# Reordering the next image's projection jobs and re-dividing the fill counts across the cluster and MLP phases

A Trainium2 kernel in Tile, reviewed for correctness before it was run.

## The reference

~~~python
import numpy as np
import jax
import jax.numpy as jnp
def _softmax(x, axis=-1):
    return jax.nn.softmax(x, axis=axis)
def _gelu(x):
    return jax.nn.gelu(x, approximate=True)
def _silu(x):
    return jax.nn.silu(x)
def _sigmoid(x):
    return jax.nn.sigmoid(x)
def _layernorm(x, axis=-1, eps=1e-5):
    m = jnp.mean(x, axis=axis, keepdims=True)
    v = jnp.var(x, axis=axis, keepdims=True)
    return (x - m) / jnp.sqrt(v + eps)
def _scatter_add(tgt, idx, src, axis=0):
    return tgt.at[idx].add(src)
def _segment_sum(src, seg, n):
    return jax.ops.segment_sum(src, seg, n)
kernel_name = 'mk_conv_seq_d2_conv_nchw256_6d8f5b'
def setup_inputs(seed: int = 0):
    np.random.seed(seed)
    _w = jnp.asarray
    def _rec_inputs():
        import jax
        import jax.numpy as jnp
        _gk = jax.random.key(seed)
        x = -0.0002928 + 1 * jax.random.normal(jax.random.fold_in(_gk, 1), (4, 256, 64, 64), jnp.float32)
        return x
    x = _rec_inputs()
    def _L0_conv_setup():
        import jax, jax.numpy as jnp
        import numpy as np
        C = 256
        CQK = C // 8
        key = jax.random.key(seed)
        ks = jax.random.split(key, 8)
        x = jax.random.normal(ks[0], (4, C, 64, 64), dtype=jnp.float32)
        wq = jax.random.normal(ks[1], (CQK, C), dtype=jnp.float32) * (1.0 / np.sqrt(C))
        bq = jnp.zeros((CQK,), dtype=jnp.float32)
        wk = jax.random.normal(ks[2], (CQK, C), dtype=jnp.float32) * (1.0 / np.sqrt(C))
        bk = jnp.zeros((CQK,), dtype=jnp.float32)
        wv = jax.random.normal(ks[3], (C, C), dtype=jnp.float32) * (1.0 / np.sqrt(C))
        bv = jnp.zeros((C,), dtype=jnp.float32)
        gamma = jax.random.normal(ks[4], (1,), dtype=jnp.float32) * 0.1
        return {'x': x, 'wq': wq, 'bq': bq, 'wk': wk, 'bk': bk, 'wv': wv, 'bv': bv, 'gamma': gamma}
    _L0_conv_all = _L0_conv_setup()
    _L0_conv_in = {k: v for k, v in _L0_conv_all.items() if k in ('wq', 'bq', 'wk', 'bk', 'wv', 'bv', 'gamma', )}
    del _L0_conv_all
    def _L1_conv_setup():
        import jax, jax.numpy as jnp
        import numpy as np
        HEADS, HEAD_DIM = (4, 24)
        FOLD, PROP = (2, 2)
        GN_EPS = 1e-05
        BN_EPS = 0.001
        B, C, H, W = (16, 256, 64, 64)
        OUT = 256
        ED = HEADS * HEAD_DIM
        def conv1x1(x, w, b=None):
            y = jnp.einsum('oc,bchw->bohw', w, x)
            return y if b is None else y + b[None, :, None, None]
        def group_norm(x, g, b):
            m = x.mean(axis=(1, 2, 3), keepdims=True)
            v = x.var(axis=(1, 2, 3), keepdims=True)
            return (x - m) * jax.lax.rsqrt(v + GN_EPS) * g[None, :, None, None] + b[None, :, None, None]
        def batch_norm(x, g, b, m, v):
            s = (g * jax.lax.rsqrt(v + BN_EPS))[None, :, None, None]
            return (x - m[None, :, None, None]) * s + b[None, :, None, None]
        def pool(t):
            b, c, h, w = t.shape
            return t.reshape(b, c, PROP, h // PROP, PROP, w // PROP).mean(axis=(3, 5))
        def cluster(x, f_w, f_b, v_w, v_b, proj_w, proj_b, alpha, beta):
            Bb, Cc, Hh, Ww = x.shape
            feat = conv1x1(x, f_w, f_b)
            val = conv1x1(x, v_w, v_b)
            def split(t):
                t = t.reshape(Bb * HEADS, HEAD_DIM, FOLD, Hh // FOLD, FOLD, Ww // FOLD)
                return t.transpose(0, 2, 4, 1, 3, 5).reshape(-1, HEAD_DIM, Hh // FOLD, Ww // FOLD)
            xf, vf = (split(feat), split(val))
            b, c, h, w = xf.shape
            cen = pool(xf).reshape(b, c, -1).transpose(0, 2, 1)
            v_cen = pool(vf).reshape(b, c, -1).transpose(0, 2, 1)
            pts = xf.reshape(b, c, -1).transpose(0, 2, 1)
            v2 = vf.reshape(b, c, -1).transpose(0, 2, 1)
            cn = cen * jax.lax.rsqrt((cen * cen).sum(-1, keepdims=True) + 1e-12)
            pn = pts * jax.lax.rsqrt((pts * pts).sum(-1, keepdims=True) + 1e-12)
            sim = jax.nn.sigmoid(beta + alpha * jnp.einsum('bmc,bnc->bmn', cn, pn))
            mask = jax.nn.one_hot(jnp.argmax(sim, axis=1), sim.shape[1], axis=1, dtype=sim.dtype)
            sim = sim * mask
            agg = (jnp.einsum('bmn,bnc->bmc', sim, v2) + v_cen) / (mask.sum(-1, keepdims=True) + 1.0)
            out = jnp.einsum('bmn,bmc->bnc', sim, agg)
            out = out.transpose(0, 2, 1).reshape(b, c, h, w)
            out = out.reshape(Bb * HEADS, FOLD, FOLD, c, h, w).transpose(0, 3, 1, 4, 2, 5).reshape(Bb, ED, Hh, Ww)
            return conv1x1(out, proj_w, proj_b)
        def _forward(x, gn1_w, gn1_b, f_w, f_b, v_w, v_b, proj_w, proj_b, sim_alpha, sim_beta, ls1, gn2_w, gn2_b, mlp_w1, mlp_b1, mlp_w2, mlp_b2, ls2, dw_w, dw_g, dw_b, dw_m, dw_v, pw_w, pw_g, pw_b, pw_m, pw_v):
            y = x + ls1[None, :, None, None] * cluster(group_norm(x, gn1_w, gn1_b), f_w, f_b, v_w, v_b, proj_w, proj_b, sim_alpha, sim_beta)
            hdn = conv1x1(group_norm(y, gn2_w, gn2_b), mlp_w1, mlp_b1)
            hdn = conv1x1(jax.nn.gelu(hdn), mlp_w2, mlp_b2)
            y = y + ls2[None, :, None, None] * hdn
            z = jax.nn.relu(batch_norm(y * dw_w[None, :, None, None], dw_g, dw_b, dw_m, dw_v))
            z = jax.nn.relu(batch_norm(conv1x1(z, pw_w), pw_g, pw_b, pw_m, pw_v))
            return z
        key = jax.random.key(seed)
        ks = jax.random.split(key, 8)
        r = lambda k, s: jax.random.normal(k, s, jnp.float32) * 0.02
        return dict(x=jax.random.normal(ks[0], (B, C, H, W), jnp.float32), gn1_w=jnp.ones((C,)), gn1_b=jnp.zeros((C,)), f_w=r(ks[1], (ED, C)), f_b=jnp.zeros((ED,)), v_w=r(ks[2], (ED, C)), v_b=jnp.zeros((ED,)), proj_w=r(ks[3], (C, ED)), proj_b=jnp.zeros((C,)), sim_alpha=jnp.ones(()), sim_beta=jnp.zeros(()), ls1=jnp.full((C,), 1e-05), gn2_w=jnp.ones((C,)), gn2_b=jnp.zeros((C,)), mlp_w1=r(ks[4], (4 * C, C)), mlp_b1=jnp.zeros((4 * C,)), mlp_w2=r(ks[5], (C, 4 * C)), mlp_b2=jnp.zeros((C,)), ls2=jnp.full((C,), 1e-05), dw_w=r(ks[6], (C,)), dw_g=jnp.ones((C,)), dw_b=jnp.zeros((C,)), dw_m=jnp.zeros((C,)), dw_v=jnp.ones((C,)), pw_w=r(ks[7], (OUT, C)), pw_g=jnp.ones((OUT,)), pw_b=jnp.zeros((OUT,)), pw_m=jnp.zeros((OUT,)), pw_v=jnp.ones((OUT,)))
    _L1_conv_all = _L1_conv_setup()
    _L1_conv_in = {k: v for k, v in _L1_conv_all.items() if k in ('gn1_w', 'gn1_b', 'f_w', 'f_b', 'v_w', 'v_b', 'proj_w', 'proj_b', 'sim_alpha', 'sim_beta', 'ls1', 'gn2_w', 'gn2_b', 'mlp_w1', 'mlp_b1', 'mlp_w2', 'mlp_b2', 'ls2', 'dw_w', 'dw_g', 'dw_b', 'dw_m', 'dw_v', 'pw_w', 'pw_g', 'pw_b', 'pw_m', 'pw_v', )}
    del _L1_conv_all
    return {
        "x": x,
        "L0_conv_wq": _L0_conv_in["wq"],
        "L0_conv_bq": _L0_conv_in["bq"],
        "L0_conv_wk": _L0_conv_in["wk"],
        "L0_conv_bk": _L0_conv_in["bk"],
        "L0_conv_wv": _L0_conv_in["wv"],
        "L0_conv_bv": _L0_conv_in["bv"],
        "L0_conv_gamma": _L0_conv_in["gamma"],
        "L1_conv_gn1_w": _L1_conv_in["gn1_w"],
        "L1_conv_gn1_b": _L1_conv_in["gn1_b"],
        "L1_conv_f_w": _L1_conv_in["f_w"],
        "L1_conv_f_b": _L1_conv_in["f_b"],
        "L1_conv_v_w": _L1_conv_in["v_w"],
        "L1_conv_v_b": _L1_conv_in["v_b"],
        "L1_conv_proj_w": _L1_conv_in["proj_w"],
        "L1_conv_proj_b": _L1_conv_in["proj_b"],
        "L1_conv_sim_alpha": _L1_conv_in["sim_alpha"],
        "L1_conv_sim_beta": _L1_conv_in["sim_beta"],
        "L1_conv_ls1": _L1_conv_in["ls1"],
        "L1_conv_gn2_w": _L1_conv_in["gn2_w"],
        "L1_conv_gn2_b": _L1_conv_in["gn2_b"],
        "L1_conv_mlp_w1": _L1_conv_in["mlp_w1"],
        "L1_conv_mlp_b1": _L1_conv_in["mlp_b1"],
        "L1_conv_mlp_w2": _L1_conv_in["mlp_w2"],
        "L1_conv_mlp_b2": _L1_conv_in["mlp_b2"],
        "L1_conv_ls2": _L1_conv_in["ls2"],
        "L1_conv_dw_w": _L1_conv_in["dw_w"],
        "L1_conv_dw_g": _L1_conv_in["dw_g"],
        "L1_conv_dw_b": _L1_conv_in["dw_b"],
        "L1_conv_dw_m": _L1_conv_in["dw_m"],
        "L1_conv_dw_v": _L1_conv_in["dw_v"],
        "L1_conv_pw_w": _L1_conv_in["pw_w"],
        "L1_conv_pw_g": _L1_conv_in["pw_g"],
        "L1_conv_pw_b": _L1_conv_in["pw_b"],
        "L1_conv_pw_m": _L1_conv_in["pw_m"],
        "L1_conv_pw_v": _L1_conv_in["pw_v"],
    }
def reference(x, L0_conv_wq, L0_conv_bq, L0_conv_wk, L0_conv_bk, L0_conv_wv, L0_conv_bv, L0_conv_gamma, L1_conv_gn1_w, L1_conv_gn1_b, L1_conv_f_w, L1_conv_f_b, L1_conv_v_w, L1_conv_v_b, L1_conv_proj_w, L1_conv_proj_b, L1_conv_sim_alpha, L1_conv_sim_beta, L1_conv_ls1, L1_conv_gn2_w, L1_conv_gn2_b, L1_conv_mlp_w1, L1_conv_mlp_b1, L1_conv_mlp_w2, L1_conv_mlp_b2, L1_conv_ls2, L1_conv_dw_w, L1_conv_dw_g, L1_conv_dw_b, L1_conv_dw_m, L1_conv_dw_v, L1_conv_pw_w, L1_conv_pw_g, L1_conv_pw_b, L1_conv_pw_m, L1_conv_pw_v):
    import jax
    import jax.numpy as jnp
    def _L0_conv_ref(x, wq, bq, wk, bk, wv, bv, gamma):
        import jax, jax.numpy as jnp
        import numpy as np
        C = 256
        CQK = C // 8
        B, Cc, H, W = x.shape
        N = H * W
        xf = x.reshape(B, Cc, N)
        q = jnp.einsum('oc,bcn->bno', wq, xf) + bq
        k = jnp.einsum('oc,bcn->bon', wk, xf) + bk[None, :, None]
        attn = jax.nn.softmax(jnp.einsum('bnd,bdm->bnm', q, k), axis=-1)
        v = jnp.einsum('oc,bcn->bon', wv, xf) + bv[None, :, None]
        out = jnp.einsum('bcn,bmn->bcm', v, attn).reshape(B, Cc, H, W)
        return gamma[0] * out + x
    def _L1_conv_ref(x, gn1_w, gn1_b, f_w, f_b, v_w, v_b, proj_w, proj_b, sim_alpha, sim_beta, ls1, gn2_w, gn2_b, mlp_w1, mlp_b1, mlp_w2, mlp_b2, ls2, dw_w, dw_g, dw_b, dw_m, dw_v, pw_w, pw_g, pw_b, pw_m, pw_v):
        import jax, jax.numpy as jnp
        import numpy as np
        HEADS, HEAD_DIM = (4, 24)
        FOLD, PROP = (2, 2)
        GN_EPS = 1e-05
        BN_EPS = 0.001
        B, C, H, W = (16, 256, 64, 64)
        OUT = 256
        ED = HEADS * HEAD_DIM
        def conv1x1(x, w, b=None):
            y = jnp.einsum('oc,bchw->bohw', w, x)
            return y if b is None else y + b[None, :, None, None]
        def group_norm(x, g, b):
            m = x.mean(axis=(1, 2, 3), keepdims=True)
            v = x.var(axis=(1, 2, 3), keepdims=True)
            return (x - m) * jax.lax.rsqrt(v + GN_EPS) * g[None, :, None, None] + b[None, :, None, None]
        def batch_norm(x, g, b, m, v):
            s = (g * jax.lax.rsqrt(v + BN_EPS))[None, :, None, None]
            return (x - m[None, :, None, None]) * s + b[None, :, None, None]
        def pool(t):
            b, c, h, w = t.shape
            return t.reshape(b, c, PROP, h // PROP, PROP, w // PROP).mean(axis=(3, 5))
        def cluster(x, f_w, f_b, v_w, v_b, proj_w, proj_b, alpha, beta):
            Bb, Cc, Hh, Ww = x.shape
            feat = conv1x1(x, f_w, f_b)
            val = conv1x1(x, v_w, v_b)
            def split(t):
                t = t.reshape(Bb * HEADS, HEAD_DIM, FOLD, Hh // FOLD, FOLD, Ww // FOLD)
                return t.transpose(0, 2, 4, 1, 3, 5).reshape(-1, HEAD_DIM, Hh // FOLD, Ww // FOLD)
            xf, vf = (split(feat), split(val))
            b, c, h, w = xf.shape
            cen = pool(xf).reshape(b, c, -1).transpose(0, 2, 1)
            v_cen = pool(vf).reshape(b, c, -1).transpose(0, 2, 1)
            pts = xf.reshape(b, c, -1).transpose(0, 2, 1)
            v2 = vf.reshape(b, c, -1).transpose(0, 2, 1)
            cn = cen * jax.lax.rsqrt((cen * cen).sum(-1, keepdims=True) + 1e-12)
            pn = pts * jax.lax.rsqrt((pts * pts).sum(-1, keepdims=True) + 1e-12)
            sim = jax.nn.sigmoid(beta + alpha * jnp.einsum('bmc,bnc->bmn', cn, pn))
            mask = jax.nn.one_hot(jnp.argmax(sim, axis=1), sim.shape[1], axis=1, dtype=sim.dtype)
            sim = sim * mask
            agg = (jnp.einsum('bmn,bnc->bmc', sim, v2) + v_cen) / (mask.sum(-1, keepdims=True) + 1.0)
            out = jnp.einsum('bmn,bmc->bnc', sim, agg)
            out = out.transpose(0, 2, 1).reshape(b, c, h, w)
            out = out.reshape(Bb * HEADS, FOLD, FOLD, c, h, w).transpose(0, 3, 1, 4, 2, 5).reshape(Bb, ED, Hh, Ww)
            return conv1x1(out, proj_w, proj_b)
        def _forward(x, gn1_w, gn1_b, f_w, f_b, v_w, v_b, proj_w, proj_b, sim_alpha, sim_beta, ls1, gn2_w, gn2_b, mlp_w1, mlp_b1, mlp_w2, mlp_b2, ls2, dw_w, dw_g, dw_b, dw_m, dw_v, pw_w, pw_g, pw_b, pw_m, pw_v):
            y = x + ls1[None, :, None, None] * cluster(group_norm(x, gn1_w, gn1_b), f_w, f_b, v_w, v_b, proj_w, proj_b, sim_alpha, sim_beta)
            hdn = conv1x1(group_norm(y, gn2_w, gn2_b), mlp_w1, mlp_b1)
            hdn = conv1x1(jax.nn.gelu(hdn), mlp_w2, mlp_b2)
            y = y + ls2[None, :, None, None] * hdn
            z = jax.nn.relu(batch_norm(y * dw_w[None, :, None, None], dw_g, dw_b, dw_m, dw_v))
            z = jax.nn.relu(batch_norm(conv1x1(z, pw_w), pw_g, pw_b, pw_m, pw_v))
            return z
        return _forward(x, gn1_w, gn1_b, f_w, f_b, v_w, v_b, proj_w, proj_b, sim_alpha, sim_beta, ls1, gn2_w, gn2_b, mlp_w1, mlp_b1, mlp_w2, mlp_b2, ls2, dw_w, dw_g, dw_b, dw_m, dw_v, pw_w, pw_g, pw_b, pw_m, pw_v)
    def _gn(v, G=32, eps=1e-5):
        B_, C_, H_, W_ = v.shape
        g = v.reshape(B_, G, C_ // G, H_, W_)
        m = jnp.mean(g, axis=(2, 3, 4), keepdims=True)
        s = jnp.var(g, axis=(2, 3, 4), keepdims=True)
        return ((g - m) / jnp.sqrt(s + eps)).reshape(v.shape)
    def _ln_c(v, eps=1e-6):
        m = jnp.mean(v, axis=1, keepdims=True)
        s = jnp.var(v, axis=1, keepdims=True)
        return (v - m) / jnp.sqrt(s + eps)
    def _ln_t(v, eps=1e-5):
        m = jnp.mean(v, axis=-1, keepdims=True)
        s = jnp.var(v, axis=-1, keepdims=True)
        return (v - m) / jnp.sqrt(s + eps)
    def _to_tokens(v):
        B_, C_, H_, W_ = v.shape
        return v.reshape(B_, C_, H_ * W_).transpose(0, 2, 1)
    def _from_tokens(t, like):
        B_, C_, H_, W_ = like.shape
        return t.transpose(0, 2, 1).reshape(B_, C_, H_, W_)
    x = _L0_conv_ref(x, L0_conv_wq, L0_conv_bq, L0_conv_wk, L0_conv_bk, L0_conv_wv, L0_conv_bv, L0_conv_gamma)
    x = _L1_conv_ref(x, L1_conv_gn1_w, L1_conv_gn1_b, L1_conv_f_w, L1_conv_f_b, L1_conv_v_w, L1_conv_v_b, L1_conv_proj_w, L1_conv_proj_b, L1_conv_sim_alpha, L1_conv_sim_beta, L1_conv_ls1, L1_conv_gn2_w, L1_conv_gn2_b, L1_conv_mlp_w1, L1_conv_mlp_b1, L1_conv_mlp_w2, L1_conv_mlp_b2, L1_conv_ls2, L1_conv_dw_w, L1_conv_dw_g, L1_conv_dw_b, L1_conv_dw_m, L1_conv_dw_v, L1_conv_pw_w, L1_conv_pw_g, L1_conv_pw_b, L1_conv_pw_m, L1_conv_pw_v)
    return x
~~~

## The kernel before

This version passed the check below.

Parts that the change does not touch are left out, as marked.

~~~python
from contextlib import ExitStack
import concourse.bass as bass
import concourse.tile as tile
from concourse import mybir
from concourse.masks import make_identity
from concourse._compat import with_exitstack
F32 = mybir.dt.float32
F32R = mybir.dt.float32r
AF = mybir.ActivationFunctionType
ALU = mybir.AluOpType
AX = mybir.AxisListType
P = 128
B, C, H, W = 4, 256, 64, 64
N = H * W
KC = C // P
NB = 512
NBLK = N // NB
XT = 1024
D = 32
HEADS, HD = 4, 24
ED = HEADS * HD
HID = 4 * C
GN_EPS = 1e-5
BN_EPS = 1e-3
L2_EPS = 1e-12
RG, GRP = 4, N // NB
LEAD, SLOTS = 11, 10
SEVEN = 7
QW = NB // 2
B21, B11, B12, B22 = range(4)
PAIR = slice(B11, B12 + 1), slice(B21, B22 + 1, 3)
PC = [
# ... lines 33 to 35 left out
PV = {"b1": 0, "f_b": 8, "bq": 9, "bk": 10, "alpha": 11, "beta": 12, "gamma": 13}
NPV = 14
K_H4, K_H64, K_BD, K_POOL = 0, 4, 68, 164
NK = 676
# ... lines 40 to 57 left out
):
    nc = tc.nc
    PSUM = bass.MemoryType.PSUM
    const = ctx.enter_context(tc.tile_pool(name="const", bufs=1))
    big = ctx.enter_context(tc.tile_pool(name="big", bufs=1))
    spool = ctx.enter_context(tc.tile_pool(name="spool", bufs=3 + SLOTS))
    swap = ctx.enter_context(tc.tile_pool(name="swap", bufs=1))
    work = ctx.enter_context(tc.tile_pool(name="work", bufs=2))
    small = ctx.enter_context(tc.tile_pool(name="small", bufs=2))
    ps_s = ctx.enter_context(tc.tile_pool(name="ps_s", bufs=2, space=PSUM))
    ps_a = ctx.enter_context(tc.tile_pool(name="ps_a", bufs=1, space=PSUM))
    ps_m = ctx.enter_context(tc.tile_pool(name="ps_m", bufs=2, space=PSUM))
    dram = ctx.enter_context(tc.tile_pool(name="dram", bufs=2, space=bass.MemoryType.DRAM))
    def everywhere(dst, rows, name):
        d = dram.tile([NB], F32, tag="row", name=f"row_{name}")
        nc.sync.dma_start(out=d.rearrange("(a b) -> a b", b=D), in_=rows)
        nc.sync.dma_start(out=dst, in_=d.partition_broadcast(P))
    def load_x(b, t, dma=nc.sync):
        xb = x[b].rearrange("(k p) h w -> p k (h w)", p=P)
        xt = spool.tile([P, KC, XT], F32, tag="s", name=f"x_{b}_{t}")
# ... lines 78 to 80 left out
    probe = const.tile([P, 1], F32, name="probe")
    nc.gpsimd.memset(probe, 1.0)
    behind = []
    def loaded(name, ap, shape):
        t = const.tile(shape, F32, name=name)
# ... lines 86 to 88 left out
    wqk_s = const.tile([P, KC, 2, D], F32, name="wqk_s")
    for k in range(KC):
        nc.scalar.dma_start(out=wqk_s[:, k], in_=wqk[k * P : (k + 1) * P, :, :D])
    wv_s = const.tile([P, KC, C], F32, name="wv_s")
    nc.sync.dma_start(out=wv_s, in_=wv.rearrange("(k p) m -> p k m", p=P))
    bqk_s = const.tile([P, 2], F32, name="bqk_s")
# ... lines 95 to 102 left out
    pc_s = const.tile([P, KC, len(PC)], F32, name="pc_s")
    nc.gpsimd.dma_start(out=pc_s, in_=pc.rearrange("(k p) n -> p k n", p=P))
    h64 = loaded("h64", consts[:, K_H64:K_BD], [P, 64])
    pool_w = const.tile([P, 8, 32], F32, name="pool_w")
# ... lines 107 to 114 left out
    def load_mix(b):
        own_w["mix"] = swap.tile([P, KC, 2, 2 * ED + 32], F32, tag="mix", name=f"mix_{b}")
# ... lines 117 to 121 left out
    fvb = const.tile([P, 2 * ED], F32, name="fvb")
    wproj_s = const.tile([ED + 1, C], F32, name="wproj_s")
# ... lines 124 to 140 left out
    ident = const.tile([P, P], F32, name="ident")
    make_identity(nc, ident)
    ones = const.tile([P, P], F32, name="ones")
    nc.gpsimd.memset(ones, 1.0)
    avg = const.tile([P, P], F32, name="avg")
    nc.gpsimd.memset(avg, 1.0 / P)
    left = const.tile([P, P], F32, name="left")
    nc.vector.tensor_tensor(left, ident, avg, ALU.subtract)
    rank = const.tile([P, 4], F32, name="rank")
# ... lines 150 to 162 left out
    dw_d = const.tile([P, KC], F32, name="dw_d")
    dw_e = const.tile([P, KC], F32, name="dw_e")
    pw_s = const.tile([P, KC], F32, name="pw_s")
    pw_e = const.tile([P, KC], F32, name="pw_e")
    lsb1 = const.tile([P, KC], F32, name="lsb1")
    ab = const.tile([P, 2], F32, name="ab")
    wf_t = const.tile([ED, C], F32, name="wf_t")
    fb_w = pv_s[:ED, PV["f_b"] : PV["f_b"] + 1].to_broadcast([ED, P])
    def load_mlp(b):
        w1_s = own_w["w1"] = swap.tile([P, KC, HID], F32, tag="w1", name=f"w1_{b}")
        w2_s = own_w["w2"] = swap.tile([P, HID // P, C], F32, tag="w2", name=f"w2_{b}")
# ... lines 174 to 200 left out
    def wf():
        tps = ps_m.tile([P, NB], F32, tag="m", name="wf_p")
# ... lines 203 to 209 left out
    gab = const.tile([P, 2 * KC], F32, name="gab")
    def table(f):
        nc.scalar.activation(probe, probe, f)
    def group_norm(b, which, stats, fill, between=lambda: None, meanwhile=lambda: None):
        nm = f"{which}_{b}"
        mv = small.tile([P, 2], F32, tag="mv", name=f"mv_{nm}")
        nc.vector.bn_aggr(mv, stats.rearrange("p i s -> p (i s)"))
        ps1 = ps_a.tile([P, NB], F32, tag="a0", name=f"gnm_{nm}")
        nc.tensor.matmul(ps1[:, 0:1], left, mv[:, 0:1], start=True, stop=True)
        nc.tensor.matmul(ps1[:, 1:2], avg, mv[:, 0:1], start=True, stop=True)
        fill(1)
        dv = small.tile([P, 2], F32, tag="dv", name=f"dv_{nm}")
        nc.vector.tensor_copy(dv, ps1[:, 0:2])
# ... lines 223 to 227 left out
        ps2 = ps_a.tile([P, NB], F32, tag="a1", name=f"gnv_{nm}")
        nc.tensor.matmul(ps2[:, 0:1], avg, mv[:, 1:2], start=True, stop=True)
        rstd = small.tile([P, 1], F32, tag="rstd", name=f"rstd_{nm}")
        rsqrt(rstd, ps2[:, 0:1], GN_EPS, meanwhile)
        fill(3 if which == "gn1" else 2)
        ga = small.tile([P, KC], F32, tag="ga", name=f"ga_{nm}")
        gb = small.tile([P, KC], F32, tag="gb", name=f"gb_{nm}")
# ... lines 235 to 242 left out
    def attention(b, xs, ys):
        own = {}
        stats = small.tile([P, 2 * NBLK, 6], F32, tag="stats", name=f"st1_{b}")
        cells = small.tile([P, KC, NBLK, 4], F32, tag="cells", name=f"cells_{b}")
# ... lines 247 to 258 left out
        def halves_of(which, i, hi, lo, ps, dma=nc.sync):
            col = 1 if which == "k" else 0
            if which not in own:
                own[which] = dram.tile([NBLK // RG, P, 4, NB], F32, tag=which, name=f"{which}_{b}")
# ... lines 263 to 274 left out
        def staged(name, which, dma=nc.sync):
            st = spool.tile([P, 4, NB], F32R, tag="s", name=f"st_{b}_{name}")
            ps = ps_s.tile([P, 2, NB], F32, tag="s", name=f"pr_{b}_{name}")
# ... lines 278 to 281 left out
        def halved(which, i):
            ps = ps_m.tile([P, NB], F32, tag="m", name=f"{which}p_{b}_{i}")
            parts = [
                big.tile([P, NB], F32R, tag="k", bufs=2, name=f"hl{j}_{which}_{b}_{i}")
                for j in range(2)
            ]
            projected(which, i, ps)
            halves_of(which, i, *parts, ps)
        vps = {}
        def v_half(i):
            if i == 0:
                own["v"] = big.tile([P, N // P, C], F32, tag="v", name=f"v_{b}")
            if i % 2 == 0:
                vps[0] = ps_m.tile([P, 2, C], F32, tag="m", name=f"vp_{b}_{i // 2}")
# ... lines 296 to 309 left out
        def q_block(nb):
            qs[nb] = work.tile([P, NB], F32R, tag="q", name=f"q_{b}_{nb}")
            nc.sync.dma_start(out=qs[nb].bitcast(F32), in_=stacked("q", nb))
        def k_unit(u):
            g = u % GRP
            ks[u] = big.tile([P, NB], F32R, tag="k", bufs=2, name=f"k_{b}_{u}")
            nc.sync.dma_start(out=ks[u].bitcast(F32), in_=stacked("k", g))
        def begun(u):
# ... lines 318 to 325 left out
            slots[u] = pool.tile([P, 4, 2, QW], F32, tag=tag, name=f"s_{b}_{u}")
            if g == 0:
                tops[nb] = work.tile([P, 2, NB], F32, tag="top", bufs=1, name=f"top_{b}_{nb}")
        def products(u, h):
            sc = ps_s.tile([P, 2, NB], F32, tag="s", name=f"sc_{b}_{u}_{h}")
# ... lines 331 to 401 left out
        def across(nb, tag="w2", tp=None):
            if tp is None:
                tp = turned_over(nb, ps_m.tile([P, 4, P], F32, tag="m", name=f"tt_{b}_{nb}"))
            mx = small.tile([P, 4], F32, tag="mx", name=f"mx_{b}_{nb}")
            nc.vector.tensor_reduce(mx, tp, AX.X, ALU.max)
            dg = work.tile([P, 4, P], F32, tag=tag, bufs=1, name=f"dg_{b}_{nb}")
# ... lines 408 to 414 left out
        def spare():
            if "few" not in own:
                own["few"] = swap.tile([P, 7, P], F32, tag="mix", name=f"few_{b}")
# ... lines 418 to 437 left out
        def highest(nb):
# ... lines 439 to 446 left out
            mb = work.tile([P, NB], F32, tag="w2", bufs=1, name=f"mr_{b}_{nb}")
# ... lines 448 to 451 left out
        def spread(nb, dg):
            if nb == 0:
                own["hold"] = ps_s.tile([P, 2, NB], F32, tag="s", name=f"hold_{b}")
# ... lines 455 to 474 left out
        def factors(u):
            nb, g = divmod(u, GRP)
            s = slots[u]
            if g == 0:
                accs[nb] = work.tile([P, 2, 2, QW], F32, tag="acc", bufs=1, name=f"acc_{b}_{nb}")
# ... lines 480 to 488 left out
            t31[u] = work.tile([P, 2, 2, QW], F32, tag="t13", name=f"t13_{b}_{u}")
            t4s[u] = work.tile([P, 2, QW], F32, tag="t4", bufs=1, name=f"t4_{b}_{u}")
# ... lines 491 to 503 left out
        def sums(g):
            if "sums" not in own:
                own["sums"] = [
                    spool.tile([P, GRP, 2, P], F32, tag="s", name=f"sum{j}_{b}") for j in range(3)
# ... lines 508 to 552 left out
        def gather(nb):
            acc = accs.pop(nb)
            rdens[nb] = work.tile([P, NB], F32, tag="rden", bufs=1, name=f"rden_{b}_{nb}")
            for h in range(2):
                plus(rdens[nb][:, h * QW : (h + 1) * QW], acc[:, 1 - h, 0], acc[:, 1 - h, 1])
        def evict(nb, av, i):
            if i == 0:
                ts[nb] = work.tile([P, 4, QW], F32, tag="t", bufs=1, name=f"t_{b}_{nb}")
# ... lines 561 to 598 left out
        def leave(nb):
            t = ts[nb].rearrange("p (h k) n -> p h k n", h=2)
            nc.gpsimd.tensor_tensor(t, t, over(nb), ALU.mult)
            if "t" not in own:
                own["t"] = dram.tile([NBLK // 2, P, KC, 2, NB], F32, tag="t", name=f"att_{b}")
# ... lines 604 to 645 left out
        def alone():
# ... lines 647 to 674 left out
            tp = turned_over(0, ps_m.tile([P, 4, P], F32, tag="m", name=f"tt_{b}_0"))
# ... lines 676 to 706 left out
        def weighting(next_x, fill, early, begin):
# ... lines 708 to 726 left out
            for u in range(units):
# ... lines 728 to 731 left out
                if g == 0:
                    done, av = av, [
                        pool.tile([P, NB], F32, tag=tag, name=f"av{c}_{b}_{nb}")
# ... lines 735 to 771 left out
                if short:
                    two = ps_s.tile([P, 2, NB], F32, tag="s", name=f"tt_{b}_{nb + 1}")
# ... lines 774 to 781 left out
                if u == units - 2:
                    back_one(NBLK - 2)
                maxima = due(u, 2)
                if more and nb and g == GRP - 2:
                    known(mb)
                if g + 1 < GRP or more:
                    factors(u + 1)
                if ripe:
                    next(peak)
                    mb = next(peak)
                for f in maxima:
                    f()
                if (u, 0) not in at or (u, 1) in at:
                    caught(1)
                if u in views:
                    seen(views[u], (1,))
                weigh(u, av, 2)
                if short:
                    spread(nb + 1, dgs["dg"])
                for f in due(u, 3):
                    f()
                if nb and g == 1:
                    next(den)
                elif nb and g == (4 if more else 3):
                    leave(nb - 1)
                elif nb and g == (5 if more else 4):
                    sent(nb - 1)
                weigh(u, av, 3)
                if g == 3 and nb + 2 < NBLK:
                    q_block(nb + 2)
                if g == GRP - 1 and more:
                    complete(nb, av, 0)
                tail(u)
            nb = NBLK - 1
            table(AF.Sqrt)
            two = ps_s.tile([P, 2, NB], F32, tag="s", name=f"den_{b}_{nb}")
            den, inv = two[:, 0], two[:, 1]
            for j in range(4):
                nc.tensor.matmul(
                    den[j * D : (j + 1) * D, :P],
                    ones[:, :D],
                    rdens[nb][:, j * P : (j + 1) * P],
                    start=True,
                    stop=True,
                )
            complete(nb, av, 1)
            fill(2)
            rec = work.tile([P, P], F32, tag="top", bufs=1, name=f"rec_{b}_{nb}")
            nc.vector.reciprocal(rec, den[:, :P])
            seen(nb - 1)
            pooled(nb - 1)
            for j in range(4):
                nc.tensor.matmul(
                    inv[:, j * P : (j + 1) * P],
                    ident[:, j * D : j * D + 1].to_broadcast([P, P]),
                    rec,
                    start=True,
                    stop=True,
                )
            nc.scalar.copy(rdens[nb], inv)
            fill(6)
            t = ts[nb].rearrange("p (h k) n -> p h k n", h=2)
            nc.vector.tensor_tensor(t, t, over(nb), ALU.mult)
            add_one(nb)
            seen(nb)
            return stats, cells, lambda: pooled(nb)
        parts = Parts()
        parts.ys, parts.alone, parts.weighting = ys, alone, weighting
        parts.factors, parts.sums = factors, [lambda g=g, i=i: sums(g)[i]() for g in range(SEVEN) for i in range(4)]
        parts.score, parts.fold, parts.q_block, parts.k_unit = score, fold, q_block, k_unit
        parts.maximum, parts.first, parts.exps, parts.half = maximum, first, exps, half
        parts.projections = [lambda i=i: v_half(i) for i in range(N // P)]
        for i, f in (
            (27, lambda: halved("q", 1)),
            (20, lambda: halved("k", 1)),
            (14, lambda: halved("q", 0)),
            (13, lambda: halved("k", 0)),
        ):
            parts.projections[i:i] = [f]
        return parts
    h64_q = h64[:ED].rearrange("p (q h m) -> p q h m", q=4, h=HEADS)
    def cluster(b, ys, stats, cells, rest, fill, gelu, nxt, maxima, turn):
        pool = small.tile([P, KC, 4, 4], F32, tag="pool", bufs=1, name=f"pool_{b}")
        def pooling():
            rows = cells.rearrange("p k (r two) a -> p k r two a", two=2)
            nc.vector.tensor_tensor(pool, rows[:, :, :, 0], rows[:, :, :, 1], ALU.add)
            nc.vector.tensor_scalar(pool, pool, 1.0 / 256, None, ALU.mult)
        ga, gb = group_norm(b, "gn1", stats, fill, rest, pooling)
        xns, mix = {}, own_w["mix"]
        def norm(nb):
            xns[nb] = xn = work.tile(
                [P, KC, NB], F32, tag=("t", "acc")[nb % 2], bufs=1, name=f"xn1_{b}_{nb}"
            )
            for k in range(KC):
                dst = xn[:, k, :].rearrange("p (f h w) -> p f h w", f=2, h=8)
                src = block(ys, k, nb).rearrange("p (h f w) -> p f h w", h=8, f=2)
                a, s = ga[:, k : k + 1], gb[:, k : k + 1]
                if nb < 2 and k == 0:
                    nc.vector.tensor_scalar(dst, src, a, s, ALU.mult, ALU.add)
                else:
                    nc.scalar.activation(dst, src, AF.Identity, scale=a, bias=s)
        for k in range(KC):
            nc.vector.tensor_scalar(
                pool[:, k], pool[:, k], ga[:, k : k + 1], gb[:, k : k + 1], ALU.mult, ALU.add
            )
        pcen = ps_a.tile([P, NB], F32, tag="a0", name=f"pcen_{b}")
        for k in range(KC):
            nc.tensor.matmul(
                pcen[:ED, :16],
                mix[:, k, 0, 16 : 16 + ED],
                pool[:, k].rearrange("p r a -> p (r a)"),
                start=(k == 0),
                stop=(k == KC - 1),
            )
        cen = small.tile([P, 2, 2, 2, 2], F32, tag="cen", bufs=1, name=f"cen_{b}")
        for fh in range(2):
            nc.vector.tensor_scalar(
                cen[:ED, fh],
                pcen[:ED, fh * 8 : (fh + 1) * 8].rearrange("p (i f j) -> p f i j", i=2, f=2),
                pvc("f_b", ED),
                None,
                ALU.add,
            )
        cen = cen.rearrange("p a b c d -> p (a b c d)")
        scr = work.tile([P, 2 * NB], F32, tag="top", bufs=1, name=f"scr_{b}")
        bests = [scr[:, f * 64 : (f + 1) * 64] for f in range(2)]
        rc, crn = scr[:, P : P + 64], scr[:, P + 64 : 2 * P]
        sums = scr[:, 2 * P : 2 * P + ED]
        agg = scr[:, 3 * P : 4 * P].rearrange("p (q s) -> p q s", q=4)
        oh = scr[:, NB:]
        cbd = scr[:, NB : NB + P].rearrange("p (i c) -> p i c", i=2)
        nc.vector.tensor_tensor(
            cbd[:ED, 0].rearrange("p (q h m) -> p q h m", q=4, h=HEADS),
            cen[:ED].rearrange("p (q m) -> p q m", q=4).unsqueeze(2).to_broadcast([ED, 4, HEADS, 4]),
            h64_q,
            ALU.mult,
        )
        nc.vector.tensor_tensor(cbd[:ED, 1], cbd[:ED, 0], cbd[:ED, 0], ALU.mult)
        norm(0)
        fill(1)
        wc = ps_a.tile([P, 4, 64], F32, tag="a1", name=f"wc_{b}")
        lens = ps_a.tile([P, NB], F32, tag="a0", name=f"len_{b}")
        nc.tensor.matmul(lens[:, :64], ones[:ED], cbd[:ED, 1], start=True, stop=True)
        for k in range(KC):
            nc.tensor.matmul(
                wc[:, k, :], wf_t[:, k * P : (k + 1) * P], cbd[:ED, 0], start=True, stop=True
            )
        nc.tensor.matmul(wc[:, 2, :], fb_w, cbd[:ED, 0], start=True, stop=True)
        rsqrt(crn, lens[:, :64], L2_EPS)
        crn_f = crn.rearrange("p (a f s) -> p f a s", a=2, f=2)
        for f, o in enumerate((0, 16 + 2 * ED)):
# ... lines 933 to 938 left out
        dot_b = small.tile([P, 64], F32, tag="dotb", bufs=1, name=f"dotb_{b}")
        nc.vector.tensor_tensor(dot_b, wc[:, 2], crn, ALU.mult)
        norm(1)
        fill(1)
        vf = [
            spool.tile([P, 2, 4, 2 * ED], F32, tag="s", name=f"vf_{b}_{i}") for i in range(4)
        ]
        prns = [small.tile([P, 64], F32, tag="prn", name=f"prn_{b}_{f}") for f in range(2)]
        sgs = [
            work.tile([P, NB // 2], F32, tag=f"w{f}", bufs=1, name=f"sg_{b}_{f}") for f in range(2)
        ]
        sim = spool.tile([P, 8, 4, 32], F32, tag="s", name=f"sim_{b}")
# ... lines 951 to 974 left out
            )
            nc.vector.tensor_reduce(best, quad(o), AX.X, ALU.max)
            nc.vector.tensor_tensor(quad(o), quad(o), over_m(best), ALU.is_equal)
        def weights(f):
            s = sim[:, :, 2 * f : 2 * f + 2, :16].rearrange("p j q s -> p q j s")
            nc.vector.tensor_tensor(
                s, folded(sgs[f]), folded(oh[:, f * 256 : (f + 1) * 256]), ALU.mult
            )
        later = {6: lambda: similar(0)}
        def count(f):
            nc.vector.tensor_reduce(
                bests[0].rearrange("p (q s) -> p q s", q=4)[:, 2 * f : 2 * f + 2],
                folded(oh[:, f * 256 : (f + 1) * 256]).rearrange("p q j s -> p q s j"),
                AX.X,
                ALU.add,
            )
        def heads(nb):
            fh, o = nb // 4, nb % 4
            f = vf[nb // 2][:, nb % 2, :, :ED]
            (nc.gpsimd if nb < NBLK - 1 else nc.vector).tensor_tensor(f, f, f, ALU.mult)
            nc.vector.tensor_reduce(
                prns[fh].rearrange("p (q j h) -> p q j h", q=2, j=8)[:, :, 2 * o : 2 * o + 2],
                f.rearrange("p (g j) (h e) -> p g j h e", g=2, h=HEADS),
                AX.X,
                ALU.add,
            )
        for nb in range(NBLK):
            fh, o = nb // 4, nb % 4
            if 1 < nb + 1 < NBLK:
                norm(nb + 1)
            if nb in later:
                later[nb]()
            xn = xns.pop(nb)
            ps = ps_s.tile([P, 2, 2, C], F32, tag="s", name=f"fv_{b}_{nb}")
            for j in range(4):
                g = j // 2
                for k in range(KC):
                    nc.tensor.matmul(
                        ps[:, g, j % 2, : 2 * ED + 16],
                        xn[:, k, j * P : (j + 1) * P],
                        mix[:, k, fh, 16 * g : 16 * g + 2 * ED + 16],
                        start=(k == 0),
                        stop=(k == KC - 1),
                    )
            for g in range(2):
                q = 2 * fh + g
                nc.vector.tensor_tensor(
                    vf[nb // 2][:, nb % 2, 2 * g : 2 * g + 2, :],
                    ps[:, g, :, 16 - 16 * g : 16 - 16 * g + 2 * ED],
                    fvb.unsqueeze(1).to_broadcast([P, 2, 2 * ED]),
                    ALU.add,
                )
                d0 = 2 * ED * g
                nc.vector.tensor_tensor(
                    folded(sgs[fh])[:, g, 2 * o : 2 * o + 2],
                    ps[:, g, :, d0 : d0 + 16],
                    dot_b[:, q * 16 : (q + 1) * 16].unsqueeze(1).to_broadcast([P, 2, 16]),
                    ALU.add,
                )
            if nb:
                heads(nb - 1)
        agg_p = ps_a.tile([P, NB], F32, tag="a0", name=f"agg_{b}")
        def summed(w, first):
            for j in range(8):
                for q in range(4):
                    nc.tensor.matmul(
                        agg_p[q * 32 : (q + 1) * 32, :ED],
                        w(j, q),
                        vf[2 * (q // 2) + j // 4][:, (j // 2) % 2, 2 * (q % 2) + j % 2, ED:],
                        start=(first and j == 0),
                        stop=(not first and j == 7),
                    )
        fill(4)
        heads(NBLK - 1)
        similar(1)
        summed(lambda j, q: pool_w[:, j], True)
        gelu(1)
        turn()
        fill(8)
        table(AF.Sqrt)
        affine(0)
        largest(0)
        affine(1)
        largest(1)
        weights(0)
        weights(1)
        summed(lambda j, q: sim[:, j, q, :], False)
        count(0)
        count(1)
        cnt_p = ps_a.tile([P, NB], F32, tag="a1", name=f"cnt_{b}")
        nc.tensor.matmul(cnt_p[:ED, :64], ones[:, :ED], bests[0], start=True, stop=True)
        nc.scalar.copy(sums, agg_p[:, :ED])
        nc.vector.tensor_scalar(rc[:ED], cnt_p[:ED, :64], 1.0, None, ALU.add)
        nc.vector.reciprocal(rc[:ED], rc[:ED])
        nc.vector.tensor_tensor(rc[:ED], rc[:ED], h64[:ED], ALU.mult)
        sim_t = work.tile([P, 2, NB], F32, tag="t", bufs=1, name=f"simt_{b}")
        def turned(hb):
            tp = ps_s.tile([P, 2, NB], F32, tag="s", name=f"tp_{b}_{hb}")[:, 0, :]
            for j in range(4):
                nc.tensor.transpose(
                    tp[:, j * P : (j + 1) * P],
                    sim[:, 4 * hb + j].rearrange("p q s -> p (q s)"),
                    ident,
                )
            nc.scalar.copy(sim_t[:, hb], tp)
        turned(0)
        aggt = ps_a.tile([P, NB], F32, tag="a1", name=f"aggt_{b}")
        nc.tensor.transpose(aggt[:ED, :P], sums, ident)
        turned(1)
        nc.gpsimd.memset(agg, 0.0)
        nc.gpsimd.memset(agg[ED : ED + 1, :, 16:17], 1.0)
        nc.vector.tensor_tensor(
            agg[:ED, :, :16],
            aggt[:ED, :P].rearrange("p (q s) -> p q s", q=4)[:, :, :16],
            rc[:ED].rearrange("p (q s) -> p q s", q=4),
            ALU.mult,
        )
        gp = ps_a.tile([P, NB], F32, tag="a0", name=f"gp_{b}")
        nc.tensor.matmul(
            gp[:, :C],
            agg[: ED + 1].rearrange("p q s -> p (q s)"),
            wproj_s,
            start=True,
            stop=True,
        )
        g_s = work.tile([P, C], F32, tag="acc", bufs=1, name=f"g_{b}")
        nc.scalar.copy(g_s, gp[:, :C])
        fill(1)
        stats2 = small.tile([P, 2 * NBLK, 6], F32, tag="stats", name=f"st2_{b}")
        pieces = {}
        def seen(hb, c):
            for q in range(4):
                nc.vector.bn_stats(stats2[:, 4 * q + 2 * hb + c, :], pieces[hb, c, q])
        def products(*jobs):
            for (hb, c, q), bank in jobs:
                rows = slice(q * 32, (q + 1) * 32)
                nc.tensor.matmul(
                    bank,
                    g_s[rows, c * P : (c + 1) * P],
                    sim_t[rows, hb, :],
                    start=True,
                    stop=True,
                )
            for (hb, c, q), bank in jobs:
                y = pieces[hb, c, q] = ys[2 * (q // 2) + hb][:, c, :].rearrange(
                    "p (h f w) -> p f h w", h=16, f=2
                )[:, q % 2]
                if c == 0:
                    nc.vector.scalar_tensor_tensor(
                        y,
                        bank.rearrange("p (h w) -> p h w", h=16),
                        par("ls1", c),
                        y,
                        ALU.mult,
                        ALU.add,
                    )
                else:
                    add = work.tile(
                        [P, NB], F32, tag=f"w{(4 * hb + q) % 3}", bufs=1, name=f"cl_{b}_{hb}_{q}"
                    )
                    nc.scalar.activation(add, bank, AF.Identity, scale=par("ls1", c))
                    nc.gpsimd.tensor_tensor(
                        y, add.rearrange("p (h w) -> p h w", h=16), y, ALU.add
                    )
        def pair(hb, c, q):
            two = ps_s.tile([P, 2, NB], F32, tag="s", name=f"op_{b}_{hb}_{c}_{q}")
            return [((hb, c, q + i), two[:, i, :]) for i in range(2)]
        def single(hb, c, q):
            return (hb, c, q), ps_a.tile(
                [P, NB], F32, tag=f"a{q % 2}", name=f"op_{b}_{hb}_{c}_{q}"
            )
        products(*pair(0, 0, 0), *pair(0, 0, 2), single(0, 1, 0), single(0, 1, 1))
        seen(0, 0)
        fill(2)
        products(single(0, 1, 2), single(0, 1, 3), *pair(1, 0, 0), *pair(1, 0, 2))
        fill(2)
        products(single(1, 1, 0), single(1, 1, 1), *pair(1, 1, 2))
        seen(0, 1)
        seen(1, 0)
        seen(1, 1)
        if not nxt:
            fill(6)
            return stats2
        nxt.q_block(0)
        nxt.k_unit(0)
        fill(4)
        copies = []
        nxt.score(0, copies, maxima)
        copies.pop()()
        return stats2
    def late_block(b, y, gab):
        nb = NBLK - 1
        ob = out[b].rearrange("(k p) h w -> p k (h w)", p=P)
        held = {}
        def begin():
            held["x"] = spool.tile([P, 2, KC, NB], F32, tag="s", name=f"xl_{b}")
            held["y"] = spool.tile([P, 2, KC, NB], F32, tag="s", name=f"yl_{b}")
            for k in range(KC):
                nc.gpsimd.tensor_copy(held["y"][:, 0, k], y[k])
                nc.scalar.activation(
                    held["x"][:, 0, k],
                    y[k],
                    AF.Identity,
                    scale=gab[:, k : k + 1],
                    bias=gab[:, KC + k : KC + k + 1],
                )
            x = held["x"]
            nc.gpsimd.tensor_tensor(x[:, 1, 0], x[:, 0, 0], x[:, 0, 1], ALU.subtract)
        def hidden(j):
            return held["h", j // 4][:, j % 4]
        def first(j, k):
            if k == 0:
                if j % 4 == 0:
                    held["h", j // 4] = spool.tile([P, 4, NB], F32, tag="s", name=f"hl_{b}_{j}")
                held["p"] = ps_m.tile([P, NB], F32, tag="m", name=f"hlp_{b}_{j}")
            x = held["x"]
            nc.tensor.matmul(
                held["p"],
                own_w["w1"][:, k, j * P : (j + 1) * P],
                x[:, 1, 0] if k and j >= 4 else x[:, 0, k],
                start=(k == 0),
                stop=(k == KC - 1),
            )
            if k:
                nc.scalar.activation(hidden(j), held["p"], AF.Identity, bias=pvc("b1", P, j))
        def gelu(i):
            for j in range(4 * i, 4 * i + 4):
                nc.scalar.activation(hidden(j), hidden(j), AF.Gelu_apprx_tanh)
        def second(j, c):
            if j == 0:
                held["a", c] = ps_m.tile([P, NB], F32, tag="m", name=f"mol_{b}_{c}")
            nc.tensor.matmul(
                held["a", c],
                own_w["w2"][:, j, c * P : (c + 1) * P],
                hidden(j),
                start=(j == 0),
                stop=(j == HID // P - 1),
            )
            if j == HID // P - 1:
                t = work.tile([P, NB], F32, tag=f"w{c}", bufs=1, name=f"tl_{b}_{c}")
                nc.scalar.activation(t, held["a", c], AF.Identity, scale=par("ls2", c))
                nc.gpsimd.tensor_tensor(held["y"][:, 0, c], held["y"][:, 0, c], t, ALU.add)
                nc.scalar.activation(
                    held["x"][:, 1, c],
                    held["y"][:, 0, c],
                    AF.Relu,
                    scale=dw_d[:, c : c + 1],
                    bias=dw_e[:, c : c + 1],
                )
                if c:
                    x = held["x"]
                    nc.gpsimd.tensor_tensor(held["y"][:, 1, 0], x[:, 1, 0], x[:, 1, 1], ALU.subtract)
        def last(c, k):
            if k == 0:
                held["p"] = ps_m.tile([P, NB], F32, tag="m", name=f"pwl_{b}_{c}")
            x = held["x"]
            nc.tensor.matmul(
                held["p"],
# ... lines 1233 to 1255 left out
    def turn_w2(b, kept):
        a11, _, a21, a22 = quarters_w2()
        w7 = work.tile([P, h_n, P], F32, tag="rden", bufs=1, name=f"w2_7_{b}")
        nc.gpsimd.tensor_tensor(w7, a21, a11, ALU.subtract)
        s1 = work.tile([P, h_n, P], F32, tag="q", name=f"w2_1_{b}") if kept else a21
        nc.gpsimd.tensor_tensor(s1, a21, a22, ALU.subtract)
        s2 = work.tile([P, h_n, P], F32, tag="q", name=f"w2_2_{b}")
        nc.gpsimd.tensor_tensor(s2, s1, a11, ALU.subtract)
        return s1, s2, w7
    def mlp(b, ys, stats2, fill, nxt, blocks, turned, maxima):
        W_A, W_CD, W_B, W_D = own_w["q"]
# ... lines 1267 to 1269 left out
        w_bcd, w_bac, w_abcd = (
            work.tile([P, HID // 2], F32, tag=f"w{i}", bufs=1, name=f"{n}_{b}")
# ... lines 1272 to 1276 left out
        few = swap.tile([P, h_n + 3, P], F32, tag="mix", name=f"w2_3_{b}")
        w3_s, (pw_bcd, pw_bac, pw_abcd) = few[:, :h_n], (few[:, h_n + i] for i in range(3))
        nc.gpsimd.tensor_tensor(w3_s, s2_s, a12_s, ALU.add)
        ga, gb = group_norm(
            b, "gn2", stats2, fill, meanwhile=lambda: table(AF.Gelu_apprx_tanh)
        )
        ob = out[b].rearrange("(k p) h w -> p k (h w)", p=P)
        pairs = {}
        HB = NB // 2
        def norm(nb, eng):
            pairs[nb] = pr = spool.tile([P, 2, KC, NB], F32, tag="s", name=f"xn2_{b}_{nb}")
            def scaled(k):
# ... lines 1289 to 1295 left out
                )
            def parts():
                rest = factors(eng, pr[:, 0], pr[:, 1])
                scaled(0)
# ... lines 1300 to 1303 left out
                yield from rest
            rest = parts()
            next(rest)
            return rest
# ... lines 1308 to 1311 left out
        def last(nb, beside, eng, ready=False):
# ... lines 1313 to 1315 left out
            if beside:
                ps = [
                    ps_m.tile([P, NB], F32, tag="m", name=f"pw{c}_{b}_{nb}") for c in range(KC)
                ]
            else:
                two = ps_s.tile([P, 2, NB], F32, tag="s", name=f"pw_{b}_{nb}")
# ... lines 1322 to 1398 left out
        def first(nb, j, todo, slots, meanwhile=lambda: None):
            hs = work.tile([P, 2, NB], F32, tag=("t", "acc")[j % 2], bufs=1, name=f"hs_{b}_{nb}_{j}")
# ... lines 1401 to 1420 left out
        def seven(n, ws, src, sums, dst, act, todo, slots, meanwhile=lambda: None):
# ... lines 1422 to 1425 left out
            def banks(i):
                return ps_s.tile([P, 2, NB], F32, tag="s", name=f"h{i}_{b}_{n}")
# ... lines 1428 to 1517 left out
        for nb in range(blocks):
            end = nb == blocks - 1
            for j in range(4):
# ... lines 1521 to 1527 left out
                if nb == 0 and j == 0:
                    fill(N)
                if j > 1 or end:
                    rest()
# ... lines 1532 to 1535 left out
                if j == 0:
                    if nb:
                        rectify = finish(nb - 1, acc)
                    acc = [
                        ps_a.tile([P, NB], F32, tag=f"a{c}", name=f"mo{c}_{b}_{nb}")
                        for c in range(KC)
                    ]
                    if not end:
                        acc += [
                            ps_m.tile([P, NB], F32, tag="m", name=f"mo{c}_{b}_{nb}")
# ... lines 1546 to 1592 left out
        if blocks < NBLK:
            y = []
            for k in range(KC):
                y.append(work.tile([P, NB], F32, tag=f"w{k}", bufs=1, name=f"y_{b}_{k}"))
# ... lines 1597 to 1608 left out
    def filler(todo):
        def fill(n):
            for _ in range(min(n, len(todo))):
                todo.pop(0)()
        return fill
    with tc.manual_schedule():
        here = attention(0, xs0, [])
        here.alone()
        late = None
        for b in range(B):
# ... lines 1619 to 1623 left out
            begin, todo, gelu = late or (
                lambda: None,
                list(nxt.projections) if nxt else [],
                lambda i: None,
            )
            fill = filler(todo)
            stats, cells, rest = here.weighting(
                next_x, fill, (lambda: None) if b else derived, begin
            )
            turned = []
# ... lines 1634 to 1637 left out
            maxima = []
            stats2 = cluster(b, here.ys, stats, cells, rest, fill, gelu, nxt, maxima, turn)
            late = mlp(b, here.ys, stats2, fill, nxt, NBLK - (b == B - 2), turned, maxima)
            here = nxt
def _laid_out(i):
# ... lines 1643 to 1665 left out
    cst[:ED, K_H64 : K_H64 + 64] = np.tile(np.repeat(h4, 4, axis=1), (1, 4))
# ... lines 1667 to 1687 left out
def kernel(**inputs):
# ... lines 1689 to 1692 left out
    for name, a in _laid_out(inputs).items():
        arrays[f"in_{name}"] = a
        args.append(
            nc.dram_tensor(f"in_{name}", a.shape, mybir.dt.from_np(a.dtype), kind="ExternalInput").ap()
        )
    args.append(nc.dram_tensor("out_0", (B, C, H, W), F32, kind="ExternalOutput").ap())
# ... lines 1699 to 1703 left out
~~~

## The change

The next image's projections run as filler jobs in the gaps of the current image's cluster and MLP phases. The change moves the second-half key and query projections to the end of the job list. It also lowers the fill counts late in `cluster`, so more jobs are left to occupy the tensor engine during the second group norm. On the last image, where the filler is the deferred MLP block, the same jobs are spread more thinly around `similar(1)` and `gelu(1)`.

~~~diff
--- before.py
+++ after.py
@@ -850,15 +850,11 @@
         parts.factors, parts.sums = factors, [lambda g=g, i=i: sums(g)[i]() for g in range(SEVEN) for i in range(4)]
         parts.score, parts.fold, parts.q_block, parts.k_unit = score, fold, q_block, k_unit
         parts.maximum, parts.first, parts.exps, parts.half = maximum, first, exps, half
         parts.projections = [lambda i=i: v_half(i) for i in range(N // P)]
-        for i, f in (
-            (27, lambda: halved("q", 1)),
-            (20, lambda: halved("k", 1)),
-            (14, lambda: halved("q", 0)),
-            (13, lambda: halved("k", 0)),
-        ):
-            parts.projections[i:i] = [f]
+        parts.projections[14:14] = [lambda: halved("q", 0)]
+        parts.projections[13:13] = [lambda: halved("k", 0)]
+        parts.projections += [lambda: halved("k", 1), lambda: halved("q", 1)]
         return parts
     h64_q = h64[:ED].rearrange("p (q h m) -> p q h m", q=4, h=HEADS)
     def cluster(b, ys, stats, cells, rest, fill, gelu, nxt, maxima, turn):
         pool = small.tile([P, KC, 4, 4], F32, tag="pool", bufs=1, name=f"pool_{b}")
@@ -1043,15 +1039,16 @@
                         vf[2 * (q // 2) + j // 4][:, (j // 2) % 2, 2 * (q % 2) + j % 2, ED:],
                         start=(first and j == 0),
                         stop=(not first and j == 7),
                     )
-        fill(4)
+        fill(4 if nxt else 2)
         heads(NBLK - 1)
         similar(1)
+        fill(0 if nxt else 2)
         summed(lambda j, q: pool_w[:, j], True)
         gelu(1)
         turn()
-        fill(8)
+        fill(8 if nxt else 4)
         table(AF.Sqrt)
         affine(0)
         largest(0)
         affine(1)
@@ -1098,9 +1095,9 @@
             stop=True,
         )
         g_s = work.tile([P, C], F32, tag="acc", bufs=1, name=f"g_{b}")
         nc.scalar.copy(g_s, gp[:, :C])
-        fill(1)
+        fill(0 if nxt else 1)
         stats2 = small.tile([P, 2 * NBLK, 6], F32, tag="stats", name=f"st2_{b}")
         pieces = {}
         def seen(hb, c):
             for q in range(4):
@@ -1156,9 +1153,9 @@
             fill(6)
             return stats2
         nxt.q_block(0)
         nxt.k_unit(0)
-        fill(4)
+        fill(1)
         copies = []
         nxt.score(0, copies, maxima)
         copies.pop()()
         return stats2
~~~

## The check

The check is the build for the chip, then a run in the instruction-level simulator with its race detector on. The run must end, and the outputs must be finite and agree with the reference within bounds. The ways it can end:

A. it passes
B. a data race: two accesses to the same memory (SBUF, PSUM or DRAM) that nothing orders, a PSUM bank conflict among them
C. a semaphore race: a wait that different increments can meet, or an increment or clear that is not ordered with a wait and can change what the wait sees
D. deadlock or hang: instructions wait on each other for ever, whether the build finds the cycle, the simulator stops, or the run times out
E. NaN or inf turns up in an output or on the way
F. wrong values: finite, but they differ from the reference by more than the check allows
G. a read of memory that was never written or still holds another tile's data, or an access out of bounds
H. the build refuses the kernel: no space, an operand or instruction that the hardware rules do not allow, or a check of the builder such as low-precision accumulation
I. the chip stops the program with an error

## The review, before the run

**Job order.** The old list is v0–v12, k0, v13, q0, v14–v19, k1, v20–v26, q1, v27–v31. That is 36 jobs, with k1 at index 22 and q1 at index 30. The new list ends v14–v31, k1, q1, so k1 is index 34 and q1 is index 35.

**Fill counts with a next image.**
- Old: 2+6 (weighting), 1+3 (gn1), 1, 1, 4, 8, 1, 2, 2 makes 31 before `nxt.k_unit(0)`. The 31st job is exactly q1, so every `halved` call preceded the first key load. Only v jobs followed.
- New: 2+6+1+3+1+1+4+0+8+0+2+2 makes 30 before `nxt.k_unit(0)`, and `fill(1)` makes 31. Then `nxt.score(0, ...)` runs. In `mlp`, gn2 takes v29, then v30 and v31. k1 and q1 run at `fill(N)` in block 0, j = 0.

**Slots of `big` tag "k": least trusted.** `halved` takes two tiles with `big.tile([P, NB], F32R, tag="k", bufs=2, ...)`. `k_unit` takes its `ks[u]` from the same tag with the same two slots.
- The high and low parts must coexist, because both go to `halves_of(which, i, *parts, ps)`. One `halved` call therefore needs both slots.
- `ks[0]` is not the problem, since its reader `score(0)` precedes `fill(N)`.
- `ks[1]` is. `cluster` calls `k_unit(0)` explicitly, and `score(0)` evidently does not load its own unit. The natural reading is that each unit loads its successor in the hidden part of `begun`, `products` or `score`.
- In that case `ks[1]` holds the second slot when k1 runs. Its readers, the products of unit 1, come later under `manual_schedule`.
- The first half tile gets the slot of `ks[0]`. The second waits for `ks[1]` to be released.
- The engine that splits k1 stops there, so k1's `ps_m` bank is not freed. The `mo` accumulators, which take both `ps_m` slots just after `fill(N)`, cannot start either.
- If unit 1 is scored before `fill(N)`, its own prefetch of `ks[2]` gives the same cycle. Only a first load of unit 1 after `fill(N)` escapes it. No shown line establishes that.

**DRAM halves: safe.** `q_block(0)` and `k_unit(0)` read group 0, written at indices 13 and 15. Group 1 is first needed by key unit 4, after `fill(N)`.

**`ps_m` banks: safe in themselves.** v28 leaves a pair open across `score(0)`, just as v30 did before. k0 still sits inside the v12/v13 pair with the second slot free. k1 and q1 run after v31 has closed its pair.

**`spool`, 13 slots: safe.** At its fullest the cluster holds 4 `ys`, 4 next x, 4 `vf` and `sim`, which is 13 and unchanged. The delayed k1 and q1 keep two x tiles alive longer. By then `vf` and `sim` are gone, so 4 + 2 + one score tile + two or three `xn2` tiles fit.

**Last image.**
- `fill(2)` + `fill(2)` gives the same 18 jobs before `gelu(1)`, so the 16 `first` jobs precede it.
- The total by the end of `cluster` falls from 37 to 33. The 16 `first` and 16 `second` jobs still fit, unless the hidden list has more than one extra entry.
- This matters because `second` allocates `w0` and `w1`, which `mlp` then takes for its weight combinations.
- Some `last` jobs now run inside `mlp`. If `last` used a `w` tag in its hidden lines, that would also block.

**Numerics, shapes, races: safe.** No arithmetic, operand or access pattern changes. `fill(0)` pops nothing. Tile derives its waits from tile accesses, so moving whole jobs adds no unordered access.

Chances: A 37, B 1, C 1, D 56, E 1, F 1, G 2, H 1, I 0.

Forecast: D.

## The result

The version deadlocked.

~~~text
DeadlockException: Deadlock detected!
Tile hl1_k_1_1_3874 (needed by I-3884, InstTensorScalarPtr from kernel.py::265) is waiting for a slot of tag 'k' of pool 'big' (bufs=2); all of that tag's slots are held by hl0_k_1_1_3873, k_1_1_3793.
Tile mo2_0_0_3908 (needed by I-3933, InstMatmult from kernel.py::1368) is waiting for a slot of tag 'm' of pool 'ps_m' (bufs=2); all of that tag's slots are held by kp_1_1_3872, qp_1_1_3889.
If the tiles on a line above must be live at the same time, raise bufs= for their tag or give some of them another tag.
  line 1696, in kernel: with tile.TileContext(nc) as tc:
~~~

## The repair

A later version passed the same check. Against the failing version:

~~~diff
--- before.py
+++ after.py
@@ -275,24 +275,21 @@
         def staged(name, which, dma=nc.sync):
             st = spool.tile([P, 4, NB], F32R, tag="s", name=f"st_{b}_{name}")
             ps = ps_s.tile([P, 2, NB], F32, tag="s", name=f"pr_{b}_{name}")
             for j, (w, i) in enumerate(which):
                 projected(w, i, ps[:, j])
             for j, (w, i) in enumerate(which):
                 halves_of(w, i, st[:, 2 * j], st[:, 2 * j + 1], ps[:, j], dma)
         def halved(which, i):
             ps = ps_m.tile([P, NB], F32, tag="m", name=f"{which}p_{b}_{i}")
-            parts = [
-                big.tile([P, NB], F32R, tag="k", bufs=2, name=f"hl{j}_{which}_{b}_{i}")
-                for j in range(2)
-            ]
+            two = work.tile([P, 2, NB], F32R, tag="t13", name=f"hl_{which}_{b}_{i}")
             projected(which, i, ps)
-            halves_of(which, i, *parts, ps)
+            halves_of(which, i, two[:, 0], two[:, 1], ps)
         vps = {}
         def v_half(i):
             if i == 0:
                 own["v"] = big.tile([P, N // P, C], F32, tag="v", name=f"v_{b}")
             if i % 2 == 0:
                 vps[0] = ps_m.tile([P, 2, C], F32, tag="m", name=f"vp_{b}_{i // 2}")
             o = (i * P) % XT
             for k in range(KC):
                 nc.tensor.matmul(
~~~

## Why

**The fault.** The change moves the second key and query jobs past the point where the next image's key units begin to occupy the slots those jobs need. `halved` takes both its tiles with `big.tile([P, NB], F32R, tag="k", bufs=2, ...)`. `k_unit` takes `ks[u]` from the same tag and the same two slots. One `halved` call needs both slots at once, because both tiles go to `halves_of(which, i, *parts, ps)`.

**Why the version before passed.** Its list held 36 jobs, with `halved("k", 1)` at index 22 and `halved("q", 1)` at index 30. The shown fills before `nxt.k_unit(0)` are 2+6 in `weighting`, 1+3 in the first group norm, then 1, 1, 4, 8, 1, 2 and 2. They sum to 31, which takes indices 0 to 30. Every `halved` call therefore came before the first key unit.

**What the change does.** `parts.projections += [...]` puts the two calls at indices 34 and 35. The shown fills up to `nxt.k_unit(0)` now sum to 30, and `fill(1)` adds one before `nxt.score(0, copies, maxima)`. The second group norm adds 1+2, which reaches index 33. Index 34, the key job, falls to `fill(N)` in block 0 of `mlp`.

**The order of events.** The names place the stop in the MLP of image 0 (`mo2_0_0`), with image 1 as the next image. The order, by the tile numbers and, for items 2 to 4, also by the shown code, is:

1. `k_1_1_3793`, the tile of key unit 1.
2. `kp_1_1_3872`, `hl0_k_1_1_3873` and `hl1_k_1_1_3874`, from `halved("k", 1)`.
3. `qp_1_1_3889`, from `halved("q", 1)`.
4. `mo2_0_0_3908`, an MLP accumulator.

`hl0` has one slot of tag `k`, and `k_1_1` has the other. `hl1` comes after `k_1_1` in the code and waits for it to be released. I-3884, which needs `hl1`, is in `halves_of` and cannot run, so `kp_1_1` stays held. The query job's own halves lie behind it, and `qp_1_1` holds the other `ps_m` bank. `mo2_0_0` comes after both and waits for one of them, so the matmul I-3933 stands still. The cycle closes if the remaining reads of `k_1_1`, matmuls of key unit 1, come behind I-3933 on the tensor engine. That last link is inferred, since those lines are left out.

**The repair.** `halved` now takes one tile, `work.tile([P, 2, NB], F32R, tag="t13", ...)`, and passes `two[:, 0]` and `two[:, 1]`. A job needs a single slot, and it no longer shares a tag with the tiles of `k_unit`; it now shares `t13` with the tiles that `factors` takes. The wait of `hl1` on `k_1_1` disappears, so `halves_of` runs, the `ps_m` banks are freed and `mo2_0_0` can start. This is a cure, because the cyclic dependency is gone. The repair adds no space by its shape: 2 × 512 fp32 elements equal the `[P, 2, 2, QW]` tiles already under `t13`.

**What did not need changing.** The `ps_m` bank count and the accumulators are unchanged in the repair. The second line of the message is a link of the cycle that follows from the first, and it went when the first wait went. The new job order and fill counts also stay, so neither is wrong in itself. The last image's fill counts are not involved, because the stop is in image 0.

**Not settled.** The call that loads key unit 1, and its readers, are not shown. Whether the new order alone or the new counts alone would deadlock was not run. Raising `bufs` for tag `k` was not run.

## On a chip

The build stops with the deadlock, so no program reaches a chip. The cycle over slots comes from the code and is not a quirk of the checker. Waits built on it could never be met, and the Trainium skill, "Debugging Trainium Hangs", lists an unsatisfiable set of dependencies as a cause of hangs.

## The review in hindsight

The review was right in letter and in cause. The deciding step was to number the jobs in both lists and set them against the fill counts: "the 31st job is exactly q1, so every `halved` call preceded the first key load." That exposed an ordering the old list kept and no line stated. The review then noticed that `halved` and `k_unit` share tag `k` with two slots, and named `ks[1]` as the holder. The message confirms this with `hl0_k_1_1` and `k_1_1`.

It marked the early load of unit 1 as a reading of left-out lines, which was fair. The tool text bears it out as far as `k_1_1` existing before the halves.

One small gap is real. The review explains the stall of the accumulators by k1's bank alone: "so k1's `ps_m` bank is not freed." With two slots in `ps_m`, one held bank would still let the first `ps_m` accumulator start, and would stop a second one, so the forecast stall does not hang on this gap. The second bank is held by `qp_1_1`, because the query job follows at once in the same `fill(N)` and takes its bank before its own halves can be written. Counting the banks taken by both calls in the list `halved("k", 1), halved("q", 1)` would have given the message's second line exactly.

## What to carry to other kernels

When filler jobs are reordered or fill counts change, number the jobs and find which ones cross the first use of another phase's tiles. For each job that crosses, list the tags it takes and count the slots it needs at once against the tiles the other phase already holds there. A job that needs every slot of a tag must wait until every other holder has released its slot, so check whether any holder's release lies behind the job itself. Moving its temporaries into one tile of another tag, `t13`, let the new order pass here; the users of the new tag need the same check.
